# A change to a kernel

A Trainium2 kernel in Tile. Each change is traced through the code before it is run; then its result is given, and at the end why.

## The inputs

From the reference program:

~~~python
kernel_name = 'mk_adj_resnorm_d4_adj_512_889e3e'
~~~

The reference program's inputs, by name, type and shape:

~~~text
x: float32 [128, 128, 512]
adj: float32 [128, 128]
L0_gnn_weight: float32 [512, 512]
L0_gnn_bias: float32 [512]
L1_gnn_Wq: float32 [512, 512]
L1_gnn_Wk: float32 [512, 512]
L1_gnn_Wv: float32 [512, 512]
L2_gnn_W: float32 [512, 512]
L2_gnn_a: float32 [1024, 1]
L2_gnn_beta: float32 [1]
L3_gnn_b: float32 [128]
~~~

## The kernel

This version passes the check below.

~~~python
from contextlib import ExitStack
import concourse.bass as bass
import concourse.tile as tile
from concourse import mybir
from concourse.masks import make_identity
from concourse._compat import with_exitstack
FP = mybir.dt.float32
AF = mybir.ActivationFunctionType
ALU = mybir.AluOpType
AX = mybir.AxisListType
EPS = 1e-5
ALPHA = 0.2
class InOrder:
    def __init__(self, tc, engine):
        self.tc, self.engine = tc, engine
    def __getattr__(self, name):
        op = getattr(self.engine, name)
        return lambda *args, **kw: self.tc.keep_in_program_order(op(*args, **kw))
@with_exitstack
def kernel_body(
    ctx: ExitStack,
    tc: tile.TileContext,
    x: bass.AP,
    adj: bass.AP,
    w0: bass.AP,
    bias0: bass.AP,
    wq: bass.AP,
    wk: bass.AP,
    wv: bass.AP,
    w2: bass.AP,
    a2: bass.AP,
    beta: bass.AP,
    b3: bass.AP,
    out: bass.AP,
):
    nc = tc.nc
    pe, dve, act, pool = (InOrder(tc, e) for e in (nc.tensor, nc.vector, nc.scalar, nc.gpsimd))
    sync = InOrder(tc, nc.sync)
    B, N, D = x.shape
    P = 128
    assert N == P and D % P == 0
    K = D // P
    Q = P // 32
    H = D // 2
    G = 4
    NG = B // G
    WARM = 8
    assert B % G == 0 and K == 4
    const = ctx.enter_context(tc.tile_pool(name="const", bufs=1))
    data = ctx.enter_context(tc.tile_pool(name="data", bufs=2))
    work = ctx.enter_context(tc.tile_pool(name="work", bufs=1))
    small = ctx.enter_context(tc.tile_pool(name="small", bufs=4))
    psum = ctx.enter_context(tc.tile_pool(name="psum", bufs=1, space=bass.MemoryType.PSUM))
    dram = ctx.enter_context(tc.tile_pool(name="dram", bufs=2, space=bass.MemoryType.DRAM))
    def bank(name):
        return psum.tile([P, D], FP, tag="ps", name=name, bufs=3)
    def on_all(row, n):
        return bass.AP(tensor=row.tensor, offset=row.offset, ap=[[0, P], [1, n]])
    adj_sb = const.tile([P, P], FP)
    nc.sync.dma_start(adj_sb, adj)
    x1, x2, x3 = {}, {}, {}
    def load(g):
        x1[g] = data.tile([P, G, D], FP, tag="x1", name=f"x1_{g}", bufs=3)
        if g == 0:
            for b in range(G):
                nc.sync.dma_start(x1[g][:, b, :], x[b])
                if b == 1:
                    nc.sync.dma_start(bias_sb, on_all(bias0, D))
        else:
            sync.dma_start(x1[g], x[g * G : (g + 1) * G].rearrange("b n d -> n b d"))
    bias_sb = const.tile([P, D], FP)
    load(0)
    w0_sb = const.tile([P, K, D], FP)
    nc.scalar.dma_start(w0_sb, w0.rearrange("(k p) f -> p k f", p=P))
    wq_sb = work.tile([P, K, D], FP, tag="tv", name="wq_sb")
    nc.sync.dma_start(wq_sb, wq.rearrange("(k p) f -> p k f", p=P))
    wk_sb = work.tile([P, K, D], FP, tag="c", name="wk_sb")
    nc.sync.dma_start(wk_sb, wk.rearrange("(k p) f -> p k f", p=P))
    wv_sb = work.tile([P, K, D], FP, tag="xB", name="wv_sb")
    nc.sync.dma_start(wv_sb, wv.rearrange("(k p) f -> p k f", p=P))
    w2_sb = const.tile([P, K, D], FP)
    nc.sync.dma_start(w2_sb, w2.rearrange("(k p) f -> p k f", p=P))
    a_sb = data.tile([P, 2, D], FP, tag="x3", name="a_sb")
    nc.sync.dma_start(a_sb.rearrange("p s d -> p (s d)"), on_all(a2, 2 * D))
    beta_sb = const.tile([P, 1], FP)
    nc.sync.dma_start(beta_sb, on_all(beta, 1))
    b3_sb = const.tile([P, 1], FP)
    nc.sync.dma_start(b3_sb, b3.rearrange("(p o) -> p o", o=1))
    bias_halves = {0: bias_sb[:, :H], 2: bias_sb[:, H:]}
    ident = const.tile([P, P], FP)
    make_identity(nc, ident)
    for tag, n in (("r0", 2), ("r12", 1)):
        for i in range(n):
            r = psum.tile([P, 2, H], FP, tag=tag, name=f"first_{tag}_{i}", bufs=n)
            pe.matmul(r, ident, ident[:, None, :].to_broadcast([P, G, P]), start=True, stop=True)
    mhalf = const.tile([P, G], FP)
    dve.memset(mhalf, -0.5)
    adjT = const.tile([P, P], FP)
    pt = bank("p_adjT")
    pe.transpose(pt[:, :P], adj_sb, ident)
    dve.tensor_copy(adjT, pt[:, :P])
    warm = bank("p_warm")
    for i in range(WARM):
        pe.matmul(warm[:, :P], ident, ident, start=True, stop=True)
    adj_b = adj_sb[:, None, :].to_broadcast([P, G, P])
    adjT_b = adjT[:, None, :].to_broadcast([P, G, P])
    m_qk = const.tile([P, K, D], FP)
    wvT = const.tile([P, K, D], FP)
    wa = psum.tile([P, 2, D], FP, tag="wa", name="wa")
    wa_sum = const.tile([P, 2], FP)
    beta_i = const.tile([P, P], FP)
    beta_b = beta_i[:, None, :].to_broadcast([P, G, P])
    def weight_blocks(at, key, w, keep=0, tag=None):
        def blk(kh, ch):
            return w[:, 2 * kh : 2 * kh + 2, H * ch : H * ch + H]
        t = {}
        def factor(i):
            if i == 0:
                home, args = (const, {}) if tag is None else (data, dict(tag=tag))
                u = home.tile([P, 3 + keep, 2, H], FP, name=f"t_{key}", **args)
                t.update({2: u[:, 0], 3: u[:, 1], 4: u[:, 2]})
                t[1] = u[:, 3] if keep else blk(0, 1)
                bw[key] = {
                    1: blk(0, 0), 2: blk(1, 0), 3: blk(1, 1), 4: t[4], 5: t[1], 6: t[2], 7: t[3],
                }
            to, left, op, right = (
                (3, blk(1, 1), ALU.subtract, blk(0, 1)),
                (2, t[3], ALU.add, blk(0, 0)),
                (4, blk(1, 0), ALU.subtract, t[2]),
                (1, blk(0, 1), ALU.subtract, blk(0, 0)),
            )[i]
            dve.tensor_tensor(t[to], left, right, op)
        for i in range(4):
            emit(at[i], factor, i)
    bw = {}
    def prepare_v(c):
        pv = bank(f"p_wv{c}")
        for e in range(K):
            pe.transpose(pv[:, e * P : (e + 1) * P], wv_sb[:, e, c * P : (c + 1) * P], ident)
        act.copy(wvT[:, c, :], pv)
    col = const.tile([P, 2, K], FP)
    def prepare_dots(k):
        for i in range(2):
            scr = work.tile([P, D], FP, tag="scr", name=f"scr_wa_{i}_{k}", bufs=2)
            dve.scalar_tensor_tensor(
                scr,
                w2_sb[:, k, :],
                1.0,
                a_sb[:, i, :],
                op0=ALU.mult,
                op1=ALU.mult,
                accum_out=col[:, i, k : k + 1],
            )
    def prepare_rows():
        for i in range(2):
            for k in range(K):
                pe.transpose(
                    wa[:, i, k * P : (k + 1) * P],
                    col[:, i, k : k + 1].to_broadcast([P, P]),
                    ident,
                )
    pieces = []
    def emit(at, f, *args):
        pieces.append((at, lambda: f(*args)))
    def each(at, f):
        for b in range(len(at)):
            emit(at[b], f, b)
    def row(at, step, n=G):
        return [at + i * step for i in range(n)]
    TABLE = dict(
        load=[-20], y=row(0.5, 1), y_sums=row(4.3, 0.5), y_w=row(7, 1, 7),
        stats0=row(14.4, 0.4), norm0=[16.2], apply0=row(16.8, 0.33),
        turn=row(21.4, 1), turn_blocks=row(18.4, 0.6),
        move=row(20.5, 0.1), x_sums=row(25.3, 0.5), m=row(28, 1, 7), scores=row(36.5, 1),
        masked=[39.95], squares=[40.4], turn_rel=[40.3],
        move_rel=row(41.2, 0.1), inverse=[42.5], v=row(42, 1, 7), attend=row(50.6, 1),
        residual=row(51.0, 1), dots=[51.7, 53.8, 54.9, 55.6], norm1=[54.6], scale=[57.2],
        apply1=row(65.4, 0.33),
        spread=[57.3], leaky=[62.6], weighted=[62.9], greatest=[63.9], exps=[64.0],
        divide=[65.2], turn_att=[68.6], with_beta=[69.0], turn_blocks_2=[65.7], move_2=[65.8], gather=row(71.5, 1),
        z_sums=row(75.3, 0.5), z_w=row(77, 1, 7), exp=[86.0, 87.0, 96.0, 99.6],
        elu=[86.4, 87.4, 96.8, 100.3], norm2=[101.4], apply2=row(102.4, 0.33),
        widen=[104.2, 104.9, 105.6, 106.3], top=[104.7, 105.4, 106.1, 106.8],
        norm3=[107.4], apply3=row(108.4, 0.33), store=[109.8],
    )
    FIRST = {
        0: dict(stats0=row(15.8, 0.02), norm0=[15.95], apply0=row(18.0, 0.1), turn=row(20.4, 0.3),
                dots=row(57.8, 0.1), scale=[58.9], spread=[61.6]),
        1: dict(y=row(-9.5, 0.3), y_sums=row(-4.0, 0.1), apply0=row(18.0, 0.1), turn=row(20.3, 0.3),
                x_sums=row(22.5, 0.5)),
    }
    LAST = {
        NG - 3: dict(
            exp=[0.8, 1.5, 2.2, 11.0], elu=[9.7, 12.3, 14.6, 17.2], norm2=[19.5],
            apply2=row(21.0, 0.8), widen=[24.5, 27.1, 29.7, 32.3], top=[25.5, 28.0, 30.6, 33.2],
            stats3=[27.0, 29.9, 32.2, 35.8], norm3=[42.0], apply3=row(44.0, 0.8), store=[47.4],
        ),
        NG - 2: dict(
            scale=[5.6], apply1=row(24.3, 0.8), spread=[6.9], leaky=[7.4], weighted=[9.0],
            greatest=[10.5], exps=[11.2], divide=[13.6], turn_att=[18.3], with_beta=[18.9],
            gather=row(36.7, 0.9), z_sums=row(39.95, 1.3),
            z_w=[40.0, 41.8, 43.5, 45.2, 47.0, 49.4, 51.1], exp=[51.5, 52.2, 56.2, 58.6],
            elu=row(56.9, 2.3), norm2=[66.1], apply2=row(67.7, 0.8), widen=row(73.0, 0.86),
            top=[73.7, 74.6, 78.0, 78.9], stats3=row(79.8, 0.9), norm3=[83.4],
            apply3=row(84.8, 0.8), store=[88.2],
        ),
        NG - 1: dict(
            m=[0.0, 1.73, 3.46, 5.2, 7.4, 9.1, 10.8], scores=row(12.7, 0.9), masked=[16.4],
            squares=[17.2], turn_rel=[17.1], move_rel=row(18.0, 0.1), inverse=[20.0], v=[16.7, 18.4, 21.0, 22.7, 25.3, 27.9, 30.5],
            attend=row(33.2, 0.86), residual=row(34.1, 1.65), norm1=[40.65], dots=row(40.7, 1.53),
            scale=[47.0], apply1=row(47.5, 0.8), spread=[48.9], leaky=[49.4], weighted=[51.0],
            greatest=[52.4], exps=row(53.2, 0.6), divide=row(53.9, 0.6),
            turn_att=row(54.4, 0.6), with_beta=row(54.9, 0.6), gather=[55.2, 56.1, 60.5, 65.0],
            z_w=[57.0, 61.5, 66.0, 69.5], exp=[60.6, 65.0, 69.6, 73.2],
            elu=[66.3, 68.8, 71.3, 75.5], norm2=[68.5, 71.0, 73.5, 77.7],
            apply2=[70.0, 72.5, 75.0, 79.4], widen=[77.0, 77.9, 78.8, 80.5],
            top=[83.5, 84.4, 85.3, 87.0], stats3=[86.1, 87.9, 88.8, 89.7],
            norm3=[86.9, 88.7, 89.6, 90.5], apply3=[88.3, 90.1, 91.0, 91.9],
            store=[89.2, 91.0, 91.9, 92.8],
        ),
    }
    SLOT = 2.48
    LAST_M = 28.0 * (NG - 1) + 28
    def times(g):
        t = {key: [28.0 * g + v for v in at] for key, at in TABLE.items()}
        t.update({key: [28.0 * g + v for v in at] for key, at in FIRST.get(g, {}).items()})
        t.update({key: [LAST_M + v / SLOT for v in at] for key, at in LAST.get(g, {}).items()})
        return t
    ORDER = (1, 2, 6, 5, 7, 3, 4)
    REGION = {1: 0, 6: 0, 7: 0, 4: 0, 2: 1, 5: 2, 3: 2}
    BLOCK = {1: (0, 0), 2: (0, 0), 6: (0, 1), 3: (0, 1), 5: (1, 1), 7: (1, 1), 4: (1, 0)}
    def left_factors(at, s, aT, tag, name, keep):
        def blk(nh, kh):
            return s[aT][:, 2 * kh : 2 * kh + 2, 2 * P * nh : 2 * P * (nh + 1)]
        def first():
            sums = work.tile([P, 3 + keep, 2, 2 * P], FP, tag=tag, name=f"s_{name}")
            s1, s2, s4 = (sums[:, i] for i in range(3))
            s3 = sums[:, 3] if keep else blk(1, 0)
            s["f"] = {1: blk(0, 0), 2: blk(0, 1), 3: s4, 4: blk(1, 1), 5: s1, 6: s2, 7: s3}
            pool.tensor_tensor(s1, blk(1, 0), blk(1, 1), ALU.add)
        emit(at[0], first)
        emit(at[1], lambda: pool.tensor_tensor(s["f"][6], s["f"][5], blk(0, 0), ALU.subtract))
        emit(at[2], lambda: pool.tensor_tensor(s["f"][7], blk(0, 0), blk(1, 0), ALU.subtract))
        emit(at[3], lambda: pool.tensor_tensor(s["f"][3], blk(0, 1), s["f"][6], ALU.subtract))
    def by_rows(p, a, b, first):
        for j in range(2):
            for k in range(2):
                pe.matmul(
                    p[:, j, :],
                    a[:, k, j * P : (j + 1) * P],
                    b[:, k, :],
                    start=(first and j == 0 and k == 0),
                    stop=(j == 1 and k == 1),
                    skip_group_check=True,
                )
    def by_columns(p, a, b, first):
        for c in range(2):
            for k in range(2):
                pe.matmul(
                    p[:, c, :],
                    b[:, k, c * P : (c + 1) * P],
                    a[:, k, :],
                    start=(first and c == 0 and k == 0),
                    stop=(c == 1 and k == 1),
                    skip_group_check=True,
                )
    def product(at, name, mul, s, w, c, fresh, begin=None, before=None, lead=0.7):
        r = {}
        def fill(where):
            r[where] = region(where)
            act.copy(r[where], before[where][:, None, :].to_broadcast([P, 2, H]))
        def region(where):
            return psum.tile(
                [P, 2, H],
                FP,
                tag="r0" if where == 0 else "r12",
                name=f"r{where}_{name}",
                bufs=2 if where == 0 else 1,
            )
        def step(i):
            if i == 1 and begin is not None:
                begin()
            where = REGION[i]
            first = i in (1, 2, 5)
            if first and before is not None and where in before:
                first = False
            elif first:
                r[where] = region(where)
            mul(r[where], s["f"][i], bw[w][i], first)
        def out(i):
            p, dst = r[REGION[i]], c(*BLOCK[i])
            if fresh and i in (1, 6, 5, 4):
                act.copy(dst, p)
            else:
                dve.tensor_tensor(dst, p, dst, ALU.add)
        for n, i in enumerate(ORDER):
            if before is not None and i in (1, 5):
                emit(at[n] - (0.7 if i == 5 else lead), fill, REGION[i])
            emit(at[n], step, i)
            emit(at[n] + 0.72, out, i)
    def rows_of(t):
        return lambda nh, ch: t()[:, 2 * nh : 2 * nh + 2, H * ch : H * ch + H]
    def stats(s, g, b, t):
        if b == 0:
            s["mv"] = small.tile([P, G, 2], FP, tag="mv", name=f"mv_{g}", bufs=6)
        st = small.tile([P, 6], FP, tag="st", name=f"st_{g}_{b}")
        dve.bn_stats(st, t)
        dve.bn_aggr(s["mv"][:, b, :], st)
    def norm(at, apply_at, s, g, t):
        n = G // len(at)
        def spread(i):
            sl = slice(i * n, i * n + n)
            ve = small.tile([P, n], FP, tag=f"ve{n}", name=f"ve_{g}_{i}")
            dve.tensor_scalar(ve, s["mv"][:, sl, 1], EPS, None, op0=ALU.add)
            s["r", i] = small.tile([P, n], FP, tag=f"rstd{n}", name=f"rstd_{g}_{i}")
            pool.tensor_tensor(s["r", i], ve, mhalf[:, sl], ALU.pow)
        def shift(i):
            sl = slice(i * n, i * n + n)
            s["nm", i] = small.tile([P, n], FP, tag=f"nmean{n}", name=f"nmean_{g}_{i}")
            dve.scalar_tensor_tensor(
                s["nm", i], s["mv"][:, sl, 0], -1.0, s["r", i], op0=ALU.mult, op1=ALU.mult
            )
        def apply(b):
            i, j = b // n, b % n
            act.activation(
                t()[:, b, :],
                t()[:, b, :],
                AF.Identity,
                bias=s["nm", i][:, j : j + 1],
                scale=s["r", i][:, j : j + 1],
            )
        each(at, spread)
        for i in range(len(at)):
            emit(apply_at[i * n] - 0.1, shift, i)
        each(apply_at, apply)
    def layer0(g, t):
        s = {}
        def aggregate(b):
            if b == 0:
                s["yT"] = work.tile([P, K, G * P], FP, tag="aT_yz", name=f"yT_{g}")
            p = bank(f"p_y_{g}_{b}")
            for k in range(K):
                pe.matmul(
                    p[:, k * P : (k + 1) * P],
                    x1[g][:, b, k * P : (k + 1) * P],
                    adjT,
                    start=True,
                    stop=True,
                )
            act.copy(
                s["yT"][:, :, b * P : (b + 1) * P], p.rearrange("p (k n) -> p k n", k=K)
            )
        if g > 0:
            emit(t["load"][0], load, g)
        each(t["y"], aggregate)
        left_factors(t["y_sums"], s, "yT", "s_yz", f"y_{g}", 0)
        product(
            t["y_w"],
            f"y_{g}",
            by_rows,
            s,
            "0",
            rows_of(lambda: x1[g]),
            False,
            before=bias_halves,
            lead=4.4 if g == 0 else 0.7,
        )
        each(t["stats0"], lambda b: stats(s, f"0_{g}", b, x1[g][:, b, :]))
        norm(t["norm0"], t["apply0"], s, f"0_{g}", lambda: x1[g])
    def layer1(g, t):
        s = {}
        def turn_blocks(b):
            if b == 0:
                s["xB"] = work.tile([P, Q, K, G, P // Q], FP, tag="xB", name=f"xB_{g}")
                s["xT"] = work.tile([P, K, G * P], FP, tag="aT_x", name=f"xT_{g}")
            dve.transpose(
                s["xB"][:, :, :, b, :].rearrange("p q k u -> p k q u"),
                x1[g][:, b, :].rearrange("p (k q u) -> p k q u", k=K, q=Q),
            )
        def move(a):
            n = P // Q
            for q in range(Q):
                sync.dma_start(
                    s["xT"][q * n : (q + 1) * n].rearrange("p k (b n) -> p (k b) n", b=G)[
                        :, :, a * n : (a + 1) * n
                    ],
                    s["xB"][a * n : (a + 1) * n, q].rearrange("p k b n -> p (k b) n"),
                )
        def turn(b):
            if b == 0:
                s["xT"] = work.tile([P, K, G * P], FP, tag="aT_x", name=f"xT_{g}")
            p = bank(f"p_xT_{g}_{b}")
            for k in range(K):
                pe.transpose(
                    p[:, k * P : (k + 1) * P], x1[g][:, b, k * P : (k + 1) * P], ident
                )
            act.copy(
                s["xT"][:, :, b * P : (b + 1) * P], p.rearrange("p (k n) -> p k n", k=K)
            )
        def begin_middle():
            s["tT"] = work.tile([P, K, G * P], FP, tag="tv", name=f"tT_{g}")
        def middle_block(nh, ch):
            return s["tT"][:, 2 * ch : 2 * ch + 2, 2 * P * nh : 2 * P * (nh + 1)]
        def scores(b):
            if b == 0:
                s["p"] = bank(f"p_rel_{g}")
            for k in range(K):
                pe.matmul(
                    s["p"][:, b * P : (b + 1) * P],
                    s["tT"][:, k, b * P : (b + 1) * P],
                    s["xT"][:, k, b * P : (b + 1) * P],
                    start=(k == 0),
                    stop=(k == K - 1),
                )
        def masked():
            s["rel"] = work.tile([P, G, P], FP, tag="rel", name=f"rel_{g}", bufs=2)
            dve.tensor_tensor(
                s["rel"], s["p"].rearrange("p (b n) -> p b n", b=G), adjT_b, ALU.mult
            )
        def squares():
            s["n2"] = small.tile([P, G], FP, tag="n2", name=f"n2_{g}")
            for b in range(G):
                scr = work.tile([P, P], FP, tag="sq", name=f"sq_{g}_{b}", bufs=2)
                act.activation(
                    scr, s["rel"][:, b, :], AF.Square, accum_out=s["n2"][:, b : b + 1]
                )
        def turn_rel():
            s["relB"] = work.tile([P, 2, Q, 2 * P // Q], FP, tag="relB", name=f"relB_{g}")
            s["relT"] = work.tile([P, 2, 2 * P], FP, tag="relT", name=f"relT_{g}")
            for b in range(G):
                dve.transpose(
                    s["relB"][:, b // 2].rearrange("p q (u j) -> p q u j", j=2)[:, :, :, b % 2],
                    s["rel"][:, b, :].rearrange("p (q u) -> p q u", q=Q),
                )
        def move_rel(a):
            n = P // Q
            for q in range(Q):
                sync.dma_start(
                    s["relT"][q * n : (q + 1) * n, :, 2 * a * n : 2 * (a + 1) * n],
                    s["relB"][a * n : (a + 1) * n, :, q, :],
                )
        def inverse():
            s["rn"] = small.tile([P, G], FP, tag="rn", name=f"rn_{g}")
            pool.tensor_tensor(s["rn"], s["n2"], mhalf, ALU.pow)
        def begin_values():
            s["v"] = work.tile([P, G, D], FP, tag="tv", name=f"v_{g}")
        def attend(b):
            s["o", b] = bank(f"p_o1_{g}_{b}")
            pe.matmul(
                s["o", b],
                s["relT"][:, b // 2, :].rearrange("p (n j) -> p n j", j=2)[:, :, b % 2],
                s["v"][:, b, :],
                start=True,
                stop=True,
            )
        def residual(b):
            if b == 0:
                x2[g] = data.tile([P, G, D], FP, tag="x2", name=f"x2_{g}")
            dve.scalar_tensor_tensor(
                x2[g][:, b, :],
                s["o", b],
                s["rn"][:, b : b + 1],
                x1[g][:, b, :],
                op0=ALU.mult,
                op1=ALU.add,
            )
            stats(s, f"1_{g}", b, x2[g][:, b, :])
        def dots(b):
            if b == 0:
                s["d"] = small.tile([P, 2, G], FP, tag="d12", name=f"d12_{g}")
            for i in range(2):
                scr = work.tile([P, D], FP, tag="scr", name=f"scr_{g}_{b}_{i}", bufs=2)
                dve.scalar_tensor_tensor(
                    scr,
                    x2[g][:, b, :],
                    1.0,
                    wa[:, i, :],
                    op0=ALU.mult,
                    op1=ALU.mult,
                    accum_out=s["d"][:, i, b : b + 1],
                )
        def scale_dots():
            for i in range(2):
                dve.scalar_tensor_tensor(
                    s["d"][:, i, :],
                    s["mv"][:, :, 0],
                    wa_sum[:, i : i + 1],
                    s["d"][:, i, :],
                    op0=ALU.mult,
                    op1=ALU.add,
                )
            dve.tensor_tensor(
                s["d"], s["d"], s["r", 0][:, None, :].to_broadcast([P, 2, G]), ALU.mult
            )
            s12[g] = s["d"]
        if g < 2:
            each(t["turn"], turn)
        else:
            each(t["turn_blocks"], turn_blocks)
            each(t["move"], move)
        left_factors(t["x_sums"], s, "xT", "s_x", f"x_{g}", 1)
        product(t["m"], f"m_{g}", by_columns, s, "m", middle_block, True, begin_middle)
        each(t["scores"], scores)
        emit(t["masked"][0], masked)
        emit(t["squares"][0], squares)
        emit(t["turn_rel"][0], turn_rel)
        each(t["move_rel"], move_rel)
        emit(t["inverse"][0], inverse)
        product(t["v"], f"v_{g}", by_rows, s, "v", rows_of(lambda: s["v"]), True, begin_values)
        each(t["attend"], attend)
        each(t["residual"], residual)
        each(t["dots"], dots)
        emit(t["scale"][0], scale_dots)
        norm(t["norm1"], t["apply1"], s, f"1_{g}", lambda: x2[g])
    s12 = {}
    def layer2(g, t):
        s = {}
        late = g >= NG - 2
        def spread():
            if late or g == 0:
                p = bank(f"p_s2_{g}")
                for b in range(G):
                    pe.transpose(
                        p[:, b * P : (b + 1) * P],
                        s12[g][:, 1, b : b + 1].to_broadcast([P, P]),
                        ident,
                    )
                s["s2"] = p.rearrange("p (b n) -> p b n", b=G)
            else:
                line = dram.tile([P, G], FP, tag="s2", name=f"s2d_{g}")
                sync.dma_start(line, s12[g][:, 1, :])
                wide = work.tile([P, P, G], FP, tag="s2", name=f"s2_{g}")
                sync.dma_start(
                    wide.rearrange("p n b -> p (n b)"),
                    line.rearrange("n b -> (n b)")[None, :].to_broadcast([P, P * G]),
                )
                s["s2"] = wide.rearrange("p n b -> p b n")
        def leaky():
            e = work.tile([P, G, P], FP, tag="e", name=f"e_{g}")
            dve.tensor_tensor(
                e,
                s["s2"],
                s12[g][:, 0, :, None].to_broadcast([P, G, P]),
                ALU.add,
            )
            dve.scalar_tensor_tensor(e, e, ALPHA, e, op0=ALU.mult, op1=ALU.max)
            s["e"] = e
        def weighted():
            pool.tensor_tensor(s["e"], s["e"], adj_b, ALU.mult)
        def greatest():
            s["nm"] = small.tile([P, G], FP, tag="nm", name=f"nm_{g}")
            dve.tensor_reduce(s["nm"], s["e"], AX.X, ALU.max, negate=True)
        def exps(i):
            if i == 0:
                s["sums"] = small.tile([P, G], FP, tag="sums", name=f"sums_{g}")
            for b in range(i * n, i * n + n):
                act.activation(
                    s["e"][:, b, :],
                    s["e"][:, b, :],
                    AF.Exp,
                    bias=s["nm"][:, b : b + 1],
                    accum_out=s["sums"][:, b : b + 1],
                )
        def divide(i):
            rs = small.tile([P, n], FP, tag=f"rs{n}", name=f"rs_{g}_{i}")
            dve.reciprocal(rs, s["sums"][:, i * n : i * n + n])
            if not late:
                for b in range(G):
                    e = s["e"][:, b, :]
                    dve.scalar_tensor_tensor(
                        e, e, rs[:, b : b + 1], beta_i, op0=ALU.mult, op1=ALU.add
                    )
                return
            e = s["e"][:, i * n : i * n + n, :]
            engine = pool if n == G else dve
            engine.tensor_tensor(e, e, rs[:, :, None].to_broadcast([P, n, P]), ALU.mult)
        def turn_att(i):
            if i == 0:
                s["p"] = bank(f"p_eT_{g}")
            for b in range(i * n, i * n + n):
                pe.transpose(s["p"][:, b * P : (b + 1) * P], s["e"][:, b, :], ident)
        def with_beta(i):
            if i == 0:
                s["eT"] = work.tile([P, G, P], FP, tag="eT", name=f"eT_{g}")
            dve.tensor_tensor(
                s["eT"][:, i * n : i * n + n, :],
                s["p"].rearrange("p (b n) -> p b n", b=G)[:, i * n : i * n + n, :],
                beta_b[:, i * n : i * n + n, :],
                ALU.add,
            )
        def turn_blocks():
            s["eB"] = work.tile([P, Q, G, P // Q], FP, tag="eB", name=f"eB_{g}")
            dve.transpose(
                s["eB"].rearrange("p q b u -> p b q u"),
                s["e"].rearrange("p b (q u) -> p b q u", q=Q),
            )
        def move():
            m = P // Q
            blocks = dram.tile([P, Q, G * m], FP, tag="eB", name=f"eBd_{g}")
            sync.dma_start(blocks, s["eB"].rearrange("p q b u -> p q (b u)"))
            eT = work.tile([P, Q, G, m], FP, tag="eT", name=f"eT_{g}")
            for q in range(Q):
                sync.dma_start(
                    eT[q * m : (q + 1) * m].rearrange("p a b u -> p a (b u)"),
                    blocks.rearrange("(a j) q n -> q j a n", a=Q)[q],
                )
            s["eT"] = eT.rearrange("p a b u -> p b a u")
        def gather(b):
            if b == 0:
                s["zT"] = work.tile([P, K, G * P], FP, tag="aT_yz", name=f"zT_{g}")
            p = bank(f"p_z_{g}_{b}")
            for k in range(K):
                pe.matmul(
                    p[:, k * P : (k + 1) * P],
                    x2[g][:, b, k * P : (k + 1) * P],
                    s["eT"][:, b, :],
                    start=True,
                    stop=True,
                )
            act.copy(
                s["zT"][:, :, b * P : (b + 1) * P], p.rearrange("p (k n) -> p k n", k=K)
            )
        def begin():
            s["c"] = work.tile([P, G, D], FP, tag="c", name=f"c_{g}")
            for b in range(G):
                s["c", b] = s["c"][:, b, :]
        def direct(b):
            s["c", b] = psum.tile([P, D], FP, tag="r0", name=f"c_{g}_{b}", bufs=2)
            for k in range(K):
                pe.matmul(
                    s["c", b],
                    s["zT"][:, k, b * P : (b + 1) * P],
                    w2_sb[:, k, :],
                    start=(k == 0),
                    stop=(k == K - 1),
                )
        def exp(b):
            s["m", b] = work.tile([P, D], FP, tag="m", name=f"m_{g}_{b}", bufs=3)
            act.activation(s["m", b], s["c", b], AF.Exp)
        def elu(b):
            if b == 0:
                x3[g] = data.tile([P, G, D], FP, tag="x3", name=f"x3_{g}")
            x = x3[g][:, b, :]
            dve.scalar_tensor_tensor(
                x, s["c", b], 0.0, x2[g][:, b, :], op0=ALU.max, op1=ALU.add
            )
            dve.scalar_tensor_tensor(x, s["m", b], 1.0, x, op0=ALU.min, op1=ALU.add)
            stats(s, f"2_{g}", b, x)
        n = G // len(t["exps"])
        emit(t["spread"][0], spread)
        emit(t["leaky"][0], leaky)
        emit(t["weighted"][0], weighted)
        emit(t["greatest"][0], greatest)
        each(t["exps"], exps)
        each(t["divide"], divide)
        if late:
            each(t["turn_att"], turn_att)
            each(t["with_beta"], with_beta)
        else:
            emit(t["turn_blocks_2"][0], turn_blocks)
            emit(t["move_2"][0], move)
        each(t["gather"], gather)
        if g < NG - 1:
            left_factors(t["z_sums"], s, "zT", "s_yz", f"z_{g}", 0)
            product(t["z_w"], f"z_{g}", by_rows, s, "2", rows_of(lambda: s["c"]), True, begin)
        else:
            each(t["z_w"], direct)
        each(t["exp"], exp)
        each(t["elu"], elu)
        norm(t["norm2"], t["apply2"], s, f"2_{g}", lambda: x3[g])
    def layer3(g, t):
        s = {}
        def widen(b):
            s["a", b] = bank(f"p_a_{g}_{b}")
            pe.matmul(s["a", b], adjT, x3[g][:, b, :], start=True, stop=True)
        def squares(b):
            if b == 0:
                for key in ("sq", "sum", "top", "r"):
                    s[key] = small.tile([P, G], FP, tag=f"l3_{key}", name=f"{key}_{g}", bufs=2)
            scr = work.tile([P, D], FP, tag="scr3", name=f"scr3_{g}_{b}")
            act.activation(scr, x3[g][:, b, :], AF.Square, accum_out=s["sq"][:, b : b + 1])
        def top(b):
            x = x3[g][:, b, :]
            mx = small.tile([P, 1], FP, tag="mx", name=f"mx_{g}_{b}")
            dve.tensor_reduce(mx, s["a", b], AX.X, ALU.max)
            tp = s["top"][:, b : b + 1]
            act.activation(tp, mx, AF.Relu, bias=b3_sb)
            act.activation(x, x, AF.Identity, bias=tp, accum_out=s["sum"][:, b : b + 1])
        def spread(i):
            sl = slice(i * n, i * n + n)
            s["mean", i] = small.tile([P, n], FP, tag=f"l3_mean{n}", name=f"mean3_{g}_{i}")
            dve.tensor_scalar(s["mean", i], s["sum"][:, sl], -1.0 / D, None, op0=ALU.mult)
            d = small.tile([P, n], FP, tag=f"l3_d{n}", name=f"d3_{g}_{i}")
            dve.tensor_tensor(d, s["mean", i], s["top"][:, sl], ALU.add)
            dve.scalar_tensor_tensor(d, d, -1.0, d, op0=ALU.mult, op1=ALU.mult)
            dve.tensor_scalar(s["sq"][:, sl], s["sq"][:, sl], 1.0 / D, EPS, op0=ALU.mult, op1=ALU.add)
            dve.tensor_tensor(d, d, s["sq"][:, sl], ALU.add)
            pool.tensor_tensor(s["r"][:, sl], d, mhalf[:, sl], ALU.pow)
        def shift(i):
            sl = slice(i * n, i * n + n)
            dve.tensor_tensor(s["mean", i], s["mean", i], s["r"][:, sl], ALU.mult)
        def apply(b):
            x = x3[g][:, b, :]
            act.activation(
                x,
                x,
                AF.Identity,
                bias=s["mean", b // n][:, b % n : b % n + 1],
                scale=s["r"][:, b : b + 1],
            )
        def store(i):
            for b in range(i * n, i * n + n):
                sync.dma_start(out[g * G + b], x3[g][:, b, :])
        n = G // len(t["store"])
        each(t["widen"], widen)
        for b in range(G):
            emit(t["widen"][b] - 0.1, squares, b)
        each(t["top"], top)
        each(t["norm3"], spread)
        for i in range(len(t["norm3"])):
            emit(t["apply3"][i * n] - 0.1, shift, i)
        each(t["apply3"], apply)
        each(t["store"], store)
    emit(
        6.0,
        lambda: dve.tensor_tensor(
            bias_halves[2], bias_halves[2], bias_halves[0], ALU.subtract
        ),
    )
    weight_blocks(row(-1, 0), "0", w0_sb)
    weight_blocks([11.85, 11.86, 12.85, 12.86], "k", wk_sb, 1, "x2")
    qk = {"qT": wq_sb}
    left_factors(row(12.0, 0.1), qk, "qT", "s_x", "q", 1)
    product(row(14, 1, 7), "qk", by_rows, qk, "k", rows_of(lambda: m_qk), True)
    weight_blocks([19.8, 19.81, 20.9, 20.91], "m", m_qk)
    each(row(21.0, 0.1), prepare_v)
    each([29.8, 30.4, 34.0, 34.5], prepare_dots)
    emit(34.9, lambda: dve.tensor_scalar(beta_i, ident, beta_sb, None, op0=ALU.mult))
    weight_blocks(row(36.0, 1.0), "v", wvT)
    emit(49.0, prepare_rows)
    emit(57.76, lambda: dve.tensor_reduce(wa_sum, wa, AX.X, ALU.add, negate=True))
    weight_blocks(row(72.3, 0.1), "2", w2_sb, 1)
    for g in range(NG):
        for layer in (layer0, layer1, layer2, layer3):
            layer(g, times(g))
    for _, f in sorted(pieces, key=lambda p: p[0]):
        f()
_INS = ['x', 'adj', 'L0_gnn_weight', 'L0_gnn_bias', 'L1_gnn_Wq', 'L1_gnn_Wk', 'L1_gnn_Wv',
        'L2_gnn_W', 'L2_gnn_a', 'L2_gnn_beta', 'L3_gnn_b']
_OUTS = [((128, 128, 512), 'float32')]
def kernel(**inputs):
    import numpy as _np
    import concourse.bacc as _bacc
    import concourse.tile as _tile
    from concourse import mybir as _mybir
    from concourse.bass_utils import run_bass_kernel_spmd as _run
    nc = _bacc.Bacc("TRN2", target_bir_lowering=False, num_devices=1)
    arrays, args = {}, []
    for name in _INS:
        a = _np.ascontiguousarray(inputs[name])
        arrays[f"in_{name}_dram"] = a
        args.append(nc.dram_tensor(f"in_{name}_dram", a.shape, _mybir.dt.from_np(a.dtype), kind="ExternalInput").ap())
    for i, (shape, dtype) in enumerate(_OUTS):
        dt = _mybir.dt.from_np(_np.dtype(dtype))
        args.append(nc.dram_tensor(f"out_{i}_dram", shape, dt, kind="ExternalOutput").ap())
    with _tile.TileContext(nc) as tc:
        kernel_body(tc, *args)
    r = _run(nc, [arrays], core_ids=[0])
    got = tuple(r.results[0][f"out_{i}_dram"] for i in range(len(_OUTS)))
    return got[0]
~~~

## The check

Each version is built for the chip and then run in the instruction-level simulator with its race detector on. The run must end, and the outputs must be finite and agree with the reference within bounds. A version can fail by a data race, a semaphore race, a deadlock, NaN or inf, wrong values, a read of memory that it has not written, or a refusal by the build. The simulator fills memory that was never written with NaN and refuses most reads of bytes that still belong to an earlier tile. Tile gives a tile its slot at its first write; tiles of one tag take their slots in the order in which the code first writes them, while other ready work may be reordered; a deadlock over slots is found when the kernel is built. The race detector takes semaphore waits and drains, with what follows from them, as order. Queue order serves between TensorE's matmuls and transposes, except in the row-tile case below; on another engine it does not order a compute instruction's write after an earlier compute instruction's read, whatever the distance. It also counts as data races, when nothing orders them, two engines on one PSUM bank and 32-partition quadrant, reads included; two matmuls from different row tiles of one tiling mode into one bank and quadrant; and two Pool instructions in which different Q7 cores both read or both write the same 16 partitions, the cores being counted from each operand's start partition. A wait on an engine's compute instruction covers its earlier compute instructions. Most reads of SBUF or PSUM bytes last written under another tensor's name are refused, padding included.

## Change 1, to the kernel above

~~~diff
--- before.py
+++ after.py
@@ -191,32 +191,34 @@
     }
     LAST = {
         NG - 3: dict(
-            exp=[0.8, 1.5, 2.2, 11.0], elu=[9.7, 12.3, 14.6, 17.2], norm2=[19.5],
-            apply2=row(21.0, 0.8), widen=[24.5, 27.1, 29.7, 32.3], top=[25.5, 28.0, 30.6, 33.2],
-            stats3=[27.0, 29.9, 32.2, 35.8], norm3=[42.0], apply3=row(44.0, 0.8), store=[47.4],
+            exp=[0.8, 10.5, 13.0, 18.0], elu=[4.4, 12.3, 17.2, 20.9], norm2=[23.3],
+            apply2=row(24.6, 0.8), squares3=row(28.0, 0.8), widen=[44.7, 54.9, 55.0, 59.3],
+            top=[45.6, 58.77, 58.78, 61.05], norm3=[64.32], apply3=row(66.0, 0.8), store=[69.0],
         ),
         NG - 2: dict(
-            scale=[5.6], apply1=row(24.3, 0.8), spread=[6.9], leaky=[7.4], weighted=[9.0],
-            greatest=[10.5], exps=[11.2], divide=[13.6], turn_att=[18.3], with_beta=[18.9],
-            gather=row(36.7, 0.9), z_sums=row(39.95, 1.3),
-            z_w=[40.0, 41.8, 43.5, 45.2, 47.0, 49.4, 51.1], exp=[51.5, 52.2, 56.2, 58.6],
-            elu=row(56.9, 2.3), norm2=[66.1], apply2=row(67.7, 0.8), widen=row(73.0, 0.86),
-            top=[73.7, 74.6, 78.0, 78.9], stats3=row(79.8, 0.9), norm3=[83.4],
-            apply3=row(84.8, 0.8), store=[88.2],
+            scale=[4.2], apply1=row(4.5, 0.9), spread=[6.9], leaky=[7.4], weighted=[9.0],
+            greatest=[11.5], exps=[12.2], divide=[14.6], turn_att=[18.35], with_beta=[19.6],
+            gather=row(33.1, 0.9), z_sums=row(37.0, 0.05),
+            z_w=[37.2, 38.9, 41.0, 42.7, 44.9, 46.6, 48.3], exp=[50.3, 51.0, 53.0, 57.0],
+            elu=[51.95, 54.2, 58.8, 64.35], norm2=[66.6], apply2=row(67.9, 0.8),
+            widen=[69.3, 70.2, 74.5, 77.3], top=[74.3, 74.9, 76.2, 77.7], stats3=row(75.7, 0.05),
+            norm3=[75.95], apply3=row(79.0, 0.8), store=[82.0],
         ),
         NG - 1: dict(
             m=[0.0, 1.73, 3.46, 5.2, 7.4, 9.1, 10.8], scores=row(12.7, 0.9), masked=[16.4],
-            squares=[17.2], turn_rel=[17.1], move_rel=row(18.0, 0.1), inverse=[20.0], v=[16.7, 18.4, 21.0, 22.7, 25.3, 27.9, 30.5],
-            attend=row(33.2, 0.86), residual=row(34.1, 1.65), norm1=[40.65], dots=row(40.7, 1.53),
-            scale=[47.0], apply1=row(47.5, 0.8), spread=[48.9], leaky=[49.4], weighted=[51.0],
-            greatest=[52.4], exps=row(53.2, 0.6), divide=row(53.9, 0.6),
-            turn_att=row(54.4, 0.6), with_beta=row(54.9, 0.6), gather=[55.2, 56.1, 60.5, 65.0],
-            z_w=[57.0, 61.5, 66.0, 69.5], exp=[60.6, 65.0, 69.6, 73.2],
-            elu=[66.3, 68.8, 71.3, 75.5], norm2=[68.5, 71.0, 73.5, 77.7],
-            apply2=[70.0, 72.5, 75.0, 79.4], widen=[77.0, 77.9, 78.8, 80.5],
-            top=[83.5, 84.4, 85.3, 87.0], stats3=[86.1, 87.9, 88.8, 89.7],
-            norm3=[86.9, 88.7, 89.6, 90.5], apply3=[88.3, 90.1, 91.0, 91.9],
-            store=[89.2, 91.0, 91.9, 92.8],
+            squares=[17.2], turn_rel=[20.3], inverse=[19.0],
+            v=[16.7, 18.4, 20.6, 22.3, 24.0, 25.8, 27.5],
+            attend=row(29.4, 0.86), residual=row(30.4, 0.87), stats1=row(33.9, 0.1),
+            norm1=[34.3], dots=row(34.4, 0.1), scale=[42.7], apply1=row(39.0, 0.8),
+            spread=[44.0], leaky=[44.1], weighted=[45.6],
+            greatest=[47.0], exps=row(48.0, 0.6), divide=row(48.7, 0.6),
+            turn_att=row(49.2, 0.6), with_beta=row(49.7, 0.6), gather=[50.0, 50.9, 55.2, 59.6],
+            z_w=[51.8, 56.1, 60.4, 63.9], exp=[55.3, 59.6, 63.9, 67.5],
+            elu=[56.5, 62.0, 67.5, 70.9], norm2=[58.75, 64.3, 69.8, 73.2],
+            apply2=[60.2, 65.8, 71.3, 74.7], widen=[67.45, 68.4, 73.4, 76.0],
+            stats3=[61.1, 66.65, 74.1, 76.5], norm3=[62.0, 67.45, 74.2, 76.6],
+            top=[69.86, 73.25, 75.5, 77.0],
+            apply3=[70.9, 74.3, 76.4, 78.0], store=[71.8, 75.2, 77.3, 78.9],
         ),
     }
     SLOT = 2.48
@@ -432,6 +434,15 @@
                     s["relB"][:, b // 2].rearrange("p q (u j) -> p q u j", j=2)[:, :, :, b % 2],
                     s["rel"][:, b, :].rearrange("p (q u) -> p q u", q=Q),
                 )
+        def turn_last():
+            p = bank(f"p_relT_{g}")
+            for b in range(G):
+                pe.transpose(p[:, b * P : (b + 1) * P], s["rel"][:, b, :], ident)
+            s["relT"] = work.tile([P, 2, 2 * P], FP, tag="relT", name=f"relT_{g}")
+            act.copy(
+                s["relT"].rearrange("p h (n j) -> p h j n", j=2),
+                p.rearrange("p (h j n) -> p h j n", h=2, j=2),
+            )
         def move_rel(a):
             n = P // Q
             for q in range(Q):
@@ -464,7 +475,8 @@
                 op0=ALU.mult,
                 op1=ALU.add,
             )
-            stats(s, f"1_{g}", b, x2[g][:, b, :])
+            if g < NG - 1:
+                stats(s, f"1_{g}", b, x2[g][:, b, :])
         def dots(b):
             if b == 0:
                 s["d"] = small.tile([P, 2, G], FP, tag="d12", name=f"d12_{g}")
@@ -503,12 +515,17 @@
         each(t["scores"], scores)
         emit(t["masked"][0], masked)
         emit(t["squares"][0], squares)
-        emit(t["turn_rel"][0], turn_rel)
-        each(t["move_rel"], move_rel)
+        if g < NG - 1:
+            emit(t["turn_rel"][0], turn_rel)
+            each(t["move_rel"], move_rel)
+        else:
+            emit(t["turn_rel"][0], turn_last)
         emit(t["inverse"][0], inverse)
         product(t["v"], f"v_{g}", by_rows, s, "v", rows_of(lambda: s["v"]), True, begin_values)
         each(t["attend"], attend)
         each(t["residual"], residual)
+        if g == NG - 1:
+            each(t["stats1"], lambda b: stats(s, f"1_{g}", b, x2[g][:, b, :]))
         each(t["dots"], dots)
         emit(t["scale"][0], scale_dots)
         norm(t["norm1"], t["apply1"], s, f"1_{g}", lambda: x2[g])
@@ -711,15 +728,52 @@
         def store(i):
             for b in range(i * n, i * n + n):
                 sync.dma_start(out[g * G + b], x3[g][:, b, :])
+        def spread_early(i):
+            sl = slice(i * n, i * n + n)
+            ve = small.tile([P, n], FP, tag=f"ve{n}", name=f"ve3_{g}_{i}")
+            dve.tensor_scalar(ve, s["mv"][:, sl, 1], EPS, None, op0=ALU.add)
+            s["r", i] = small.tile([P, n], FP, tag=f"l3_r{n}", name=f"r3_{g}_{i}")
+            pool.tensor_tensor(s["r", i], ve, mhalf[:, sl], ALU.pow)
+        def top_late(b):
+            if b == 0:
+                s["top"] = small.tile([P, G], FP, tag="l3_top", name=f"top_{g}", bufs=2)
+            mx = small.tile([P, 1], FP, tag="mx", name=f"mx_{g}_{b}")
+            dve.tensor_reduce(mx, s["a", b], AX.X, ALU.max)
+            tp = s["top"][:, b : b + 1]
+            dve.tensor_scalar(tp, mx, b3_sb, 0.0, op0=ALU.add, op1=ALU.max)
+        def shift_late(i):
+            sl = slice(i * n, i * n + n)
+            s["mean", i] = small.tile([P, n], FP, tag=f"l3_mean{n}", name=f"mean3_{g}_{i}")
+            m = s["mean", i]
+            dve.tensor_tensor(m, s["mv"][:, sl, 0], s["top"][:, sl], ALU.add)
+            dve.tensor_tensor(m, s["top"][:, sl], m, ALU.subtract)
+            dve.tensor_tensor(m, m, s["r", i], ALU.mult)
+        def apply_late(b):
+            x = x3[g][:, b, :]
+            act.activation(
+                x,
+                x,
+                AF.Identity,
+                bias=s["mean", b // n][:, b % n : b % n + 1],
+                scale=s["r", b // n][:, b % n : b % n + 1],
+            )
         n = G // len(t["store"])
         each(t["widen"], widen)
-        for b in range(G):
-            emit(t["widen"][b] - 0.1, squares, b)
-        each(t["top"], top)
-        each(t["norm3"], spread)
-        for i in range(len(t["norm3"])):
-            emit(t["apply3"][i * n] - 0.1, shift, i)
-        each(t["apply3"], apply)
+        if g < NG - 2:
+            squared = t.get("squares3", [v - 0.1 for v in t["widen"]])
+            each(squared, squares)
+            each(t["top"], top)
+            each(t["norm3"], spread)
+            for i in range(len(t["norm3"])):
+                emit(t["apply3"][i * n] - 0.1, shift, i)
+            each(t["apply3"], apply)
+        else:
+            each(t["stats3"], lambda b: stats(s, f"3_{g}", b, x3[g][:, b, :]))
+            each(t["norm3"], spread_early)
+            each(t["top"], top_late)
+            for i in range(len(t["norm3"])):
+                emit(t["top"][i * n + n - 1] + 0.01, shift_late, i)
+            each(t["apply3"], apply_late)
         each(t["store"], store)
     emit(
         6.0,
~~~

### Trace

1. The diff, in order.
   - `LAST[NG - 3]`: new times for exp, elu, norm2, apply2, widen, top, norm3, apply3 and store, plus a new key `squares3`. Touches tags x3, m, ps and the l3_* tags.
   - `LAST[NG - 2]`: new times for most keys. Touches tags e, ps, r0, m and x3.
   - `LAST[NG - 1]`: new times; `move_rel` goes and `stats1` comes.
   - `turn_last`: PE transposes of `rel` into a ps bank, then an ACT copy into `relT`.
   - `residual`: stats are skipped for the last group and emitted separately at `stats1`.
   - Layer 3: `spread_early`, `top_late`, `shift_late` and `apply_late` serve the last two groups. Touches mv, ve, l3_r, l3_top, l3_mean and mx.
   - No pool's `bufs` changes.

2. The time base comes first. The output is 128 x 128 x 512, so B = 128, G = 4 and NG = 32. `LAST_M` = 28*31 + 28 = 896, and every LAST value is `LAST_M + v / SLOT`. Values v of groups 29, 30 and 31 therefore compare directly. TABLE values of group g sit at 28*g + v.

3. `turn_last`: are its shapes and bytes right? The bank is [P, 512], and each b fills 128 columns, in order (h j n) with b = 2h + j. The copy views `relT` as "p h (n j) -> p h j n" with j=2. `attend` reads `relT[:, b // 2, :]` as "(n j)" at `[:, :, b % 2]`, which matches. ACT may read PSUM and write SBUF. `rel` is written at 16.4 and turned at 20.3, and attend starts at 29.4. Closed by `act.copy(s["relT"]...`, which covers all 512 columns.

4. `stats1` at 33.9 to 34.2 follows the last residual at 30.4 + 3*0.87 = 33.01 and precedes norm1 at 34.3. apply1 starts at 39.0, so `dots` at 34.4 to 34.7 read the unnormalised x2 that `scale_dots` assumes. scale at 42.7 reads mv and `s["r", 0]`, both written. This holds.

5. The ps tag has three slots; does any allocation meet three tiles whose readers come later in the code?
   - `p_rel_31` lives 12.7 to 16.4, `p_eT_30` 18.35 to 19.6, and `p_relT` is copied at once at 20.3.
   - Attends at 29.4, 30.26, 31.12 and 31.98 release at 30.4, 31.27, 32.14 and 33.01.
   - Group 29's widen at 54.9 and 55.0 gives two live; the gather at 55.2 makes three and is copied at once.
   - At the end: 31/0 at 67.45, 31/1 at 68.4, 30/0 at 69.3 (three live); top 31/0 at 69.86 frees one; 30/1 at 70.2; top 31/1 at 73.25; 31/2 at 73.4; top 30/0 at 74.3; 30/2 at 74.5.
   The count never asks for a fourth.

6. r0 has two slots for `direct`. z_w is at 51.8, 56.1, 60.4 and 63.9; elu, the last reader, is at 56.5, 62.0, 67.5 and 70.9. The third tile follows 56.5 and the fourth follows 62.0, so these fit as written. Tag m with three slots: group 30's exp at 50.3, 51.0, 53.0 and 57.0, group 31's from 55.3; elu at 51.95, 54.2, 56.5 and 58.8 keeps at most three live.

7. Layer 3 for the last groups, algebra and order. For NG-1, stats3 [61.1, 66.65, 74.1, 76.5] follow apply2 [60.2, 65.8, 71.3, 74.7]; norm3 follows each stats3; top follows widen; shift is at top + 0.01; apply3 follows. `shift_late` forms top - (mean + top), that is -mean, times r. That matches x + top normalised with a constant shift per row: the constant cancels. Numerically harmless. `top_late` gives max(mx + b3, 0), the same as Relu with bias. `spread_early` runs pow on Pool from SBUF, as `norm` does. l3_top has two slots: group 29's is first written at 45.6 and last read at norm3, 64.32; groups 31 (69.86) and 30 (74.3) then take two slots.

8. The x3 tag: `x3[g] = data.tile([P, G, D], FP, tag="x3", name=f"x3_{g}")`, with no bufs of its own, so it follows `data` with `bufs=2`. Who holds the slots when x3_31 is first written?
   - x3_28: stored at 28*28 + 109.8 = 893.8, before 896, so its slot is free early.
   - x3_29: first written by elu at v = 4.4; last read by `store` at v = 69.0.
   - x3_30: first written at v = 51.95, in the slot of x3_28; last read by store at 82.0.
   - x3_31: first written by elu b = 0 at v = 56.5.
   At 56.5 both slots belong to x3_29 and x3_30. The first write of x3_31 is `dve.scalar_tensor_tensor(x, s["c", b], 0.0, ...)`, which must wait for the release of x3_29 or x3_30.

9. Can x3_29 be released without passing that DVE instruction? Its release needs store(0), which reads what `apply` wrote at 66.0. `apply` needs `s["mean", i]` and `s["r"]`, from `spread` at 64.32 and `shift` at 65.9, both with steps on `dve`. Also `top` runs `dve.tensor_reduce` at 58.77, 58.78 and 61.05. All of these stand after 56.5 in sorted order. `dve` is `InOrder(tc, nc.vector)`, and each call passes through `self.tc.keep_in_program_order`, so DVE cannot take them ahead of the elu. x3_30 is no way out: its elus for b = 2 and 3 are at 58.8 and 64.35 on the same engine, also behind 56.5.

10. Did the earlier version have the same crossing? There, group 29 stored at 47.4 and group 31's first elu was at 66.3, so the release came first. The new table moves the store to 69.0 and the elu to 56.5, which inverts the order. No printed line gives x3 a third buffer, and the check's rule that tiles of one tag take slots in code order leaves x3_31 no other slot.

11. Remaining places, briefly. zT_31 (gather at 50.0) follows group 30's last product step at 48.3. e_31 at 44.1 follows the read of e_30 at 18.35. mv has six slots and at most four live. `squares3` at 28.0 to 30.4 follows apply2 at 24.6 to 27.0 and precedes the in-place `top`. None of these adds a fault.

12. Weighing: one fault is found, and it holds on every schedule that keeps DVE in program order. The first elu of group 31 waits for an x3 slot, while the slot's release waits for DVE work of group 29 queued behind that elu. The cycle is over slots, so the build should find it before any value or race is examined. The forecast is a deadlock on tag x3. The residual doubt is the unseen meaning of `keep_in_program_order`.

Verdict before the run: it deadlocks (chance of passing: 4 in 100).

### Result

The version deadlocked.

~~~text
DeadlockException: Deadlock detected!
Tile x3_31_16005 (needed by I-16006, InstTensorScalarPtr from kernel.py::18) is waiting for a slot of tag 'x3' of pool 'data' (bufs=2); all of that tag's slots are held by x3_29_15605, x3_30_15974.
Tile p_z_31_3_16033 (needed by I-16034, InstMatmult from kernel.py::18) is waiting for a slot of tag 'ps' of pool 'psum' (bufs=3); all of that tag's slots are held by p_a_29_1_15988, p_a_29_2_15990, p_a_29_3_16031.
If the tiles on a line above must be live at the same time, raise bufs= for their tag or give some of them another tag.
  line 820, in kernel: with _tile.TileContext(nc) as tc:
~~~

## Trying a fix

Steps 8 and 9 found this fault: x3_31_16005 needs one of the 2 slots held by x3_29_15605 and x3_30_15974. The `ps` line follows from it: p_z_31_3_16033 waits for three p_a_29 banks whose `top` reductions stand behind the blocked elu on VectorE.

~~~diff
--- before.py
+++ after.py
@@ -657,5 +657,6 @@
         def elu(b):
             if b == 0:
-                x3[g] = data.tile([P, G, D], FP, tag="x3", name=f"x3_{g}")
+                tag, bufs = ("x3", 2) if g < NG - 1 else ("x1", 3)
+                x3[g] = data.tile([P, G, D], FP, tag=tag, name=f"x3_{g}", bufs=bufs)
             x = x3[g][:, b, :]
             dve.scalar_tensor_tensor(
~~~

x3_31 takes the same-sized slot of x1_29, whose last reader, group 29's residual, stands at 866, before 896; no further load wants it. The elu then passes and `top` frees the banks. SBUF does not grow: tiles total near 204 KiB, so a third x3 buffer of 8 KiB would overrun about 208 KiB. Recounted ps, r0, r12, m and small tags fit. A race or another hidden fault is the remaining risk. Chance of passing: 88 in 100.

The patched version passed the check.

The run confirms that tag x1 gives x3_31 a slot and that no fault showed behind the deadlock; the patched version was not run on a chip. The patch cures the fault for the check and keeps the retiming whole. It adds at most a wait for x1_29's residual at 866, before 896. The total near 204 KiB was computed, and a third x3 buffer was not tried. No other printed place needs mending.

## Why change 1 failed

The rule that decides is that tiles of one tag take slots in the order of their first writes, so a waiting write deadlocks when the release of every slot it could take depends on work that a fixed-order engine holds behind that write. The slot order comes from the statement of the check, the engine's order from `InOrder`. Before the change, group 29's `store` at 47.4 came ahead of group 31's first `elu` at 66.3.

On a chip. The build stops while the instructions are being ordered, so no program exists and nothing reaches a chip.

The trace in hindsight. Steps 8 and 9 decided it. Step 10 recounts the earlier version correctly. One number in step 9 is off: `shift` is emitted at `t["apply3"][i * n] - 0.1`, and the 0.1 is taken after the division by `SLOT`, so it stands at 66.0 - 0.248, about 65.75, not 65.9; it still comes after 56.5, so the conclusion is unchanged. Step 5's "The count never asks for a fourth" holds in written order, where the tops at 58.77 and 58.78 free two banks before 59.6; the patched version passed with the `ps` tag untouched, which bears this out. Step 12's doubt about `keep_in_program_order`, whose body is not printed, is likely settled by the failing result. The runs showed no second fault.

To carry over. When a retimed schedule moves a tile's first write earlier or an older tile's last read later, list the holders of its tag at that write. Then check that at least one of those holders can be released without an instruction placed behind the write on an engine kept in program order.
